# A change to a kernel

A Trainium2 kernel in Tile. Each change is traced through the code before it is run; then its result is given, and at the end why.

## The inputs

The reference program's inputs, by name, type and shape:

~~~text
x: float32 [64, 128, 256]
ctx_1024: float32 [64, 128, 256]
mask_BxSxS2_ik1: int32 [64, 128, 128]
L0_attn_W_attn: float32 [256, 768]
L0_attn_b_attn: float32 [768]
L0_attn_W_proj: float32 [256, 256]
L0_attn_b_proj: float32 [256]
L0_attn_bias_table: float32 [32, 16]
L0_xattn_Wq: float32 [256, 256]
L0_xattn_Wk: float32 [256, 256]
L0_xattn_Wv: float32 [256, 256]
L0_xattn_Wo: float32 [256, 256]
L0_ffn_w_gate: float32 [704, 256]
L0_ffn_w_up: float32 [704, 256]
L0_ffn_w_down: float32 [256, 704]
~~~

## The kernel

This version passes the check below. Parts that the changes do not touch are left out, as marked.

~~~python
import math
from contextlib import ExitStack
import concourse.bass as bass
import concourse.tile as tile
from concourse import mybir
from concourse.masks import make_identity
from concourse._compat import with_exitstack
F32 = mybir.dt.float32
F32R = mybir.dt.float32r
BF16 = mybir.dt.bfloat16
F16 = mybir.dt.float16
I32 = mybir.dt.int32
AF = mybir.ActivationFunctionType
ALU = mybir.AluOpType
AX = mybir.AxisListType
P = 128
NB, T, C = 64, 128, 256
H, DK = 16, 16
NBUCKET = 32
FF = 704
QB = 16
GB = 2
GT = GB * T
NG = NB // GB
HB = 4
NEG = -(2.0**100)
EPS = 1e-5
BELOW_ONE = 1.0 - 2.0**-24
ROUND_C = 1.5 * 2.0**22
EXP_BITS = 0x7F800000
WB = 88
NKD = 6
ET = mybir.EngineType
LIFT = 3.96875
QKI = {"aq": False, "ak": False, "ck": True, "cq": True}
YP = False
MAN = True
REC = None
PERIOD = 1e9
TIMES = None
BANK = {
    "a.tp": "f1", "d.tp": "f1", "f.tp": "f1", "aq": "pm", "ak": "pm", "ck": "pm", "cq": "pm", "av": "pm", "cv": "pm",
    "sa0": "sa0", "sa1": "sa1", "sa2": "sa0", "sa3": "sa1", "sb0": "sb0", "sb1": "sb1", "sb2": "sb0", "sb3": "sb1",
    "y0": "yp", "y1": "yp", "g": "f0", "u": "f1", "t0": "f0", "t1": "f1", "dn": "f0",
}
BUFS = {
    "hf": 2, "am": 2, "rc": 2, "xn": 1, "st": 1, "lna": 1, "lnd": 1, "lnf": 1, "xT": 2, "xTf": 1, "parts": 2, "rest": 1,
    "dd": 8, "neg": 2, "junk": 2, "two": 2, "twoT": 2, "pr": 2, "ph": 3, "pl": 3, "rden": 2, "y": 2, "yT": 1, "xg": 5,
    "cg": 1, "mg": 1, "nm": 2, "hT": 1, "hE": 1, "ln": 2,
}
NV = 2
NROW = 6 * DK
NST = 4
@with_exitstack
def kernel_body(
    ctx: ExitStack,
    tc: tile.TileContext,
    x, cx, mask, wq1, wk1, wv1, bq1, bk1, bv1, wp1, bp1, table, onehot, flip,
    wq2, wk2, wv2, wo2, w_gate, w_up, w_down, out,
):
    nc = tc.nc
    PSUM = bass.MemoryType.PSUM
    DRAM = bass.MemoryType.DRAM
    const = ctx.enter_context(tc.tile_pool(name="const", bufs=1))
    psum = ctx.enter_context(tc.tile_pool(name="psum", bufs=1, space=PSUM))
    io = ctx.enter_context(tc.tile_pool(name="io", bufs=2))
    act = ctx.enter_context(tc.tile_pool(name="act", bufs=2))
    att = ctx.enter_context(tc.tile_pool(name="att", bufs=2))
    ff = ctx.enter_context(tc.tile_pool(name="ff", bufs=1))
    small = ctx.enter_context(tc.tile_pool(name="small", bufs=4))
    dram = ctx.enter_context(tc.tile_pool(name="dram", bufs=4, space=DRAM))
    def bank(use, name):
        return psum.tile([P, 512], F32, tag=BANK.get(use, use), name=name)
    def mm_tile(name):
        return bank("pm", name)
    ident = const.tile([P, P], F32, name="ident")
    make_identity(nc, ident)
    ident_b = const.tile([P, P], BF16, name="ident_b")
    nc.vector.tensor_copy(ident_b, ident)
    ident_r = const.tile([P, P], F32R, name="ident_r")
    nc.vector.tensor_copy(ident_r, ident)
    nident_b = const.tile([P, P], BF16, name="nident_b")
    nc.vector.tensor_scalar(nident_b, ident, -1.0, None, ALU.mult)
    lift = const.tile([P, 1], F32, name="lift")
    nc.vector.memset(lift, LIFT)
    mhalf = const.tile([P, GB], F32, name="mhalf")
    nc.vector.memset(mhalf, -0.5)
    def split(dst_h, dst_l, src):
        nc.scalar.copy(dst_h, src)
        nc.vector.tensor_tensor(dst_l, src, dst_h.bitcast(F32), ALU.subtract)
    def load_w(src, name, scale=None):
        st = ff.tile([P, 2, C], F32, tag="hf", bufs=BUFS["hf"], name=f"{name}_st")
        nc.sync.dma_start(st, src.rearrange("(c p) n -> p c n", p=P))
        if scale is not None:
            nc.vector.tensor_scalar(st, st, scale, None, ALU.mult)
        w = const.tile([P, 2, 2, C], F32R, name=name)
        split(w[:, 0], w[:, 1], st)
        return w
    def load_rows(pool, src, name, **kw):
        t = pool.tile([P, src.shape[1]], F32, name=name, **kw)
        nc.sync.dma_start(t, src.to_broadcast([P, src.shape[1]]))
        return t
    def load_flat(src, name):
        t = const.tile(list(src.shape), F32, name=name)
        nc.sync.dma_start(t, src)
        return t
    bq1_sb, bk1_sb = load_flat(bq1, "bq1_sb"), load_flat(bk1, "bk1_sb")
    nc.vector.tensor_scalar(bq1_sb, bq1_sb, 1.0 / math.sqrt(DK), None, ALU.mult)
    bias_q = const.tile([P, H, T], BF16, name="bias_q")
    bias_k = const.tile([P, 2, H, T], F32R, name="bias_k")
    wgu = const.tile([P, 2, 2, 2, FF], F32R, name="wgu")
    wd = const.tile([P, 2, NKD, C], F32R, name="wd")
    bvp = const.tile([P, C], F32, name="bvp")
    qst, kst = [], []
    for i in range(NST):
        qst.append(const.tile([P, H, T], BF16, name=f"qst{i}"))
        kst.append(const.tile([P, H, T], BF16, name=f"kst{i}"))
    pick = const.tile([P, 2 * H], BF16, name="pick")
    nc.gpsimd.memset(pick, 0.0)
    nc.vector.tensor_copy(pick[NROW:], ident[NROW:, NROW:])
    for i in range(NST):
        for a in range(2):
            sel = pick[NROW:, a * H : (a + 1) * H].unsqueeze(2).to_broadcast([2 * H, H, T])
            if a == 0:
                nc.vector.tensor_copy(kst[i][NROW:], sel)
            else:
                nc.vector.tensor_tensor(kst[i][NROW:], kst[i][NROW:], sel, ALU.add)
    vt = {}
    for kind in "ac":
        vt[kind] = [const.tile([P, GB, H, 3 * DK + 1], BF16, name=f"v_{kind}{i}") for i in range(NV)]
        for t in vt[kind]:
            nc.gpsimd.memset(t[:, :, :, 3 * DK :], 1.0)
    class Fp4:
        def __init__(self, src, rows, n, nm, half=False, exact=False):
            self.src, self.rows, self.n, self.nm, self.exact = src, rows, n, nm, exact
            self.f = 0.5 if half else 1.0
        def blk(self, ap):
            return ap.rearrange("p (b k) -> p b k", k=QB)
        def bcast(self, ap):
            return ap.unsqueeze(2).to_broadcast([self.rows, self.n // QB, QB])
        PARTS = [("am", i) for i in range(4)] + [("xn", 0)] + [("rd", i) for i in range(3)] + [("ml", 0), ("ml", 1)]
        def part(self, n, i):
            nm, nb, rows = self.nm, self.n // QB, self.rows
            if (n, i) == ("am", 0):
                self.am = small.tile([P, FF // QB], F32, tag="am" + nm[0].replace("w", "x"), bufs=BUFS["am"], name=f"am_{nm}")[:rows, :nb]
                nc.vector.tensor_reduce(self.am, self.blk(self.src), AX.X, ALU.max, apply_absolute_value=True)
            elif n == "am":
                if i == 1:
                    nc.vector.tensor_scalar(self.am, self.am, self.f / 6.0, 1e-12, ALU.mult, ALU.max)
                elif i == 2:
                    self.rc = small.tile([P, FF // QB], F32, tag="rc" + nm[0].replace("w", "x"), bufs=BUFS["rc"], name=f"rc_{nm}")[:rows, :nb]
                    nc.vector.reciprocal(self.rc, self.am)
                elif not self.exact:
                    nc.vector.tensor_scalar(self.rc, self.rc, self.f * BELOW_ONE, None, ALU.mult)
            elif n == "xn":
                self.xn = ff.tile([P, FF], F32, tag="xn", bufs=BUFS["xn"], name=f"xn_{nm}")[:rows, : self.n]
                if self.exact:
                    nc.vector.tensor_tensor(self.blk(self.xn), self.blk(self.src), self.bcast(self.rc), ALU.mult)
                    nc.vector.tensor_scalar(self.xn, self.xn, BELOW_ONE, None, ALU.mult)
                    nc.vector.tensor_scalar(self.xn.bitcast(I32), self.xn.bitcast(I32), 1, None, ALU.bitwise_or)
                else:
                    nc.gpsimd.tensor_tensor(self.blk(self.xn), self.blk(self.src), self.bcast(self.rc), ALU.mult)
            elif n == "rd":
                if i == 0:
                    self.st = ff.tile([P, FF], F32, tag="st", bufs=BUFS["st"], name=f"st_{nm}")[:rows, : self.n]
                    nc.vector.tensor_scalar(self.st.bitcast(I32), self.xn.bitcast(I32), EXP_BITS, None, ALU.bitwise_and)
                elif i == 1:
                    nc.vector.tensor_scalar(self.st, self.st, 1.0, ROUND_C, ALU.max, ALU.mult)
                else:
                    nc.vector.tensor_tensor(self.xn, self.xn, self.st, ALU.add)
            elif i == 0:
                nc.gpsimd.tensor_tensor(self.xn, self.xn, self.st, ALU.subtract)
            else:
                nc.gpsimd.tensor_tensor(self.blk(self.src), self.blk(self.xn), self.bcast(self.am), ALU.mult)
        def all(self):
            for n, i in self.PARTS:
                self.part(n, i)
    def dense(dst, lhs, rhs, nk=2, first=True, last=True):
        n = 0
        for i in range(nk):
            for a, b in ((0, 0), (0, 1), (1, 0)):
                nc.tensor.matmul(dst, lhs(a, i), rhs(b, i), start=(first and n == 0), stop=(last and n == 3 * nk - 1), skip_group_check=True)
                n += 1
    class Norm:
        def __init__(self, g, kind, ps):
            self.g, self.kind, self.nm, self.ps = g, kind, f"{kind}{g.gi}", ps
        def stats(self):
            src = self.g.xg
            st = small.tile([P, GB, 6], F32, tag="bn", bufs=BUFS["ln"], name=f"bn_{self.nm}")
            self.mv = small.tile([P, GB, 2], F32, tag="mv" + self.kind, bufs=BUFS["ln"], name=f"mv_{self.nm}")
            self.rs = small.tile([P, GB], F32, tag="rs" + self.kind, bufs=BUFS["ln"], name=f"rs_{self.nm}")
            for b in range(GB):
                nc.vector.bn_stats(st[:, b], src[:, b])
            self.st = st
        def moments(self):
            for b in range(GB):
                nc.vector.bn_aggr(self.mv[:, b], self.st[:, b])
        def variance(self):
            nc.vector.tensor_scalar(self.rs, self.mv[:, :, 1], EPS, None, ALU.add)
        def power(self):
            nc.gpsimd.tensor_tensor(self.rs, self.rs, mhalf, ALU.pow)
        def shift(self):
            self.sh = small.tile([P, GB], F32, tag="sh" + self.kind, bufs=BUFS["ln"], name=f"sh_{self.nm}")
            nc.vector.scalar_tensor_tensor(self.sh, self.mv[:, :, 0], -1.0, self.rs, ALU.mult, ALU.mult)
        def scale(self):
            tag = "ln" + self.kind
            self.ln = act.tile([P, GB, C], F32, tag=tag, bufs=BUFS[tag], name=f"ln_{self.nm}")
            for b in range(GB):
                nc.scalar.activation(
                    self.ln[:, b], self.g.xg[:, b], AF.Identity, bias=self.sh[:, b : b + 1], scale=self.rs[:, b : b + 1]
                )
        def turn(self):
            self.tp = bank(self.ps, f"tp_{self.nm}").rearrange("p (c t) -> p c t", c=2)
            for b in range(GB):
                for c in range(2):
                    nc.tensor.transpose(self.tp[:, c, b * T : (b + 1) * T], self.ln[:, b, c * P : (c + 1) * P], ident)
        def high(self):
            tag = "xTf" if self.kind == "f" else "xT"
            self.T = act.tile([P, 2, 2, GT], F32R, tag=tag, bufs=BUFS[tag], name=f"xT_{self.nm}")
            nc.scalar.copy(self.T[:, 0], self.tp)
        def low(self):
            nc.vector.tensor_tensor(self.T[:, 1], self.tp, self.T[:, 0].bitcast(F32), ALU.subtract)
        def steps(self, first="bn ag ep pow sh ln tp hi lo"):
            k = self.kind
            fs = dict(bn=self.stats, ag=self.moments, ep=self.variance, pow=self.power, sh=self.shift, ln=self.scale, tp=self.turn, hi=self.high, lo=self.low)
            return [(f"{k}.{n}", fs[n]) for n in first.split()]
    class Heads:
        def __init__(self, g, kind, srcT, w, bias=None):
            self.g, self.kind, self.nm, self.srcT, self.w, self.bias = g, kind, f"{kind}{g.gi}", srcT, w, bias
            self.order = (2, 1, 0) if kind[1] == "k" else (0, 1, 2)
# ... lines 231 to 241 left out
        def flat(self, i):
            return self.parts[:, :, self.order[i]].rearrange("p b t k -> p b (t k)")
        def part(self, i):
            if i == 0:
                self.parts = act.tile([P, GB, 3, 2, T], BF16, tag="parts", bufs=BUFS["parts"], name=f"parts_{self.nm}")
            if self.bias is None:
                nc.scalar.copy(self.flat(i), self.pp.rearrange("p b t k -> p b (t k)"))
            else:
                for t in range(2):
                    nc.scalar.activation(
                        self.parts[:, :, self.order[i], t], self.pp[:, :, t], AF.Identity, bias=self.bias[:, t : t + 1]
                    )
        def take(self, i):
            nc.tensor.matmul(
                self.pp.rearrange("p b t k -> p b (t k)"), nident_b, self.flat(i),
                start=False, stop=(i == 1), skip_group_check=True,
            )
        def rest(self):
            self.r = act.tile([P, GB, 2, T], F32, tag="rest", bufs=BUFS["rest"], name=f"rest_{self.nm}")
# ... lines 261 to 270 left out
        def mid(self):
            nc.scalar.copy(self.flat(1), self.r.rearrange("p b t k -> p b (t k)"))
        def low(self):
            nc.gpsimd.tensor_tensor(self.flat(2), self.r.rearrange("p b t k -> p b (t k)"), self.flat(1), ALU.subtract)
        def store(self, b):
            if b == 0:
                self.dd = dram.tile([GB, 3, C, T], BF16, tag="dd", bufs=BUFS["dd"], name=f"dd_{self.nm}")
            nc.sync.dma_start(
                self.dd[b].rearrange("a (t p) k -> p (a t) k", p=P), self.parts[:, b].rearrange("p a t k -> p (a t) k")
            )
        def steps(self):
            if QKI[self.kind]:
                fs = [("mm", self.product), ("p0", lambda: self.part(0)), ("n1", lambda: self.take(0)),
                      ("p1", lambda: self.part(1)), ("n2", lambda: self.take(1)), ("p2", lambda: self.part(2))]
            else:
                fs = [("mm", self.product), ("p0", lambda: self.part(0)), ("r", self.rest), ("p1", self.mid), ("p2", self.low)]
            fs += [("st0", lambda: self.store(0)), ("st1", lambda: self.store(1))]
            return [(f"{self.kind}.{n}", f) for n, f in fs]
    class Values:
        def __init__(self, g, kind, srcT, w):
            self.g, self.kind, self.nm, self.srcT, self.w = g, kind, f"{kind}{g.gi}", srcT, w
            self.v = vt[kind[0]][g.gi % NV]
        def product(self):
            self.vp = bank(self.kind, f"vp_{self.nm}").rearrange("p (b n) -> p b n", b=GB)
            srcT = self.srcT()
            for b in range(GB):
                dense(
                    self.vp[:, b], lambda a, i: srcT[:, a, i, b * T : (b + 1) * T], lambda a, i: self.w[:, a, i],
                    first=(b == 0), last=False,
                )
        def part(self, i):
            nc.scalar.copy(self.v[:, :, :, i * DK : (i + 1) * DK], self.vp.rearrange("p b (h d) -> p b h d", d=DK))
        def take(self, i):
            for b in range(GB):
                nc.tensor.matmul(
                    self.vp[:, b], nident_b, self.v[:, b, :, i * DK : (i + 1) * DK],
                    start=False, stop=(i == 1 and b == GB - 1), skip_group_check=True,
                )
        def steps(self):
            fs = [("mm", self.product), ("p0", lambda: self.part(0)), ("n1", lambda: self.take(0)),
                  ("p1", lambda: self.part(1)), ("n2", lambda: self.take(1)), ("p2", lambda: self.part(2))]
            return [(f"{self.kind}.{n}", f) for n, f in fs]
    class Attention:
        def __init__(self, g, kind, b):
            self.g, self.kind, self.b, self.nm = g, kind, b, f"{kind}{g.gi}_{b}"
            self.pr, self.ph, self.pl = {}, {}, {}
        def load(self, which):
            slot = count[which] % NST
            count[which] += 1
            src = self.g.heads[self.kind + which].dd[self.b].rearrange("a (d h) k -> (a d) (h k)", h=H)
            if which == "q":
                st = self.q = qst[slot]
            else:
                st = self.k = kst[slot]
            row = 0
            for n in (3, 2, 1):
                dst = st[row : row + n * DK].rearrange("r h k -> r (h k)")
                nc.sync.dma_start(dst, src[: n * DK] if which == "q" else src[(3 - n) * DK :])
                row += n * DK
        def scores(self, g):
            self.sa = bank(f"sa{g}", f"sa_{self.nm}_{g}").rearrange("p (r k) -> p r k", r=HB)
            for r in range(HB):
                h = g * HB + r
                nc.tensor.matmul(
                    self.sa[:, r], self.q[:NROW, h], self.k[:NROW, h], start=(r == 0),
                    stop=(self.kind == "a" and r == HB - 1), skip_group_check=True,
                )
            if self.kind == "c":
# ... lines 339 to 344 left out
        def maxima(self, g):
            if g == 0:
                self.neg = small.tile([P, H], F32, tag="neg", bufs=BUFS["neg"], name=f"neg_{self.nm}")
# ... lines 348 to 351 left out
            for r in range(HB):
                h = g * HB + r
                junk = att.tile([P, T], BF16, tag="junk", bufs=BUFS["junk"], name=f"junk_{self.nm}_{h}")
# ... lines 355 to 358 left out
        def two_parts(self):
            self.two = small.tile([P, 2, H], BF16, tag="two", bufs=BUFS["two"], name=f"two_{self.nm}")
            nc.vector.tensor_scalar(self.two[:, 0], self.neg, -1.0, None, ALU.mult)
        def two_low(self):
            nc.vector.scalar_tensor_tensor(self.two[:, 1], self.neg, -1.0, self.two[:, 0], ALU.mult, ALU.subtract)
        def turn_max(self):
            self.tm = self.sas[H // HB - 1].rearrange("p r k -> p (r k)").bitcast(BF16)[: 2 * H, :P]
            nc.tensor.transpose(self.tm, self.two.rearrange("p a h -> p (a h)"), ident_b)
        def copy_max(self):
            self.twoT = small.tile([2 * H, P], BF16, tag="twoT", bufs=BUFS["twoT"], name=f"twoT_{self.nm}")
            nc.scalar.copy(self.twoT, self.tm)
        def spread_max(self):
            nc.sync.dma_start(self.q[NROW:], self.twoT.unsqueeze(1).to_broadcast([2 * H, H, T]))
        def scores_t(self, g):
# ... lines 373 to 378 left out
            if self.kind == "a":
                for a in range(2):
                    nc.tensor.matmul(sb, ident_r, bias_k[:, a, hs], start=False, stop=(a == 1), skip_group_check=True)
            else:
                nc.tensor.matmul(
                    sb, self.g.mask[:, self.b], ident_b.unsqueeze(1).to_broadcast([P, HB, T]),
                    start=False, stop=True, skip_group_check=True,
                )
        def exponent(self, g):
            self.pr[g] = att.tile([P, HB, T], F32, tag="pr", bufs=BUFS["pr"], name=f"pr_{self.nm}_{g}")
            nc.scalar.activation(self.pr[g], self.sb[g], AF.Exp, bias=lift)
        def high(self, g):
            self.ph[g] = att.tile([P, HB, T], F16, tag="ph", bufs=BUFS["ph"], name=f"ph_{self.nm}_{g}")
            nc.scalar.copy(self.ph[g], self.pr[g])
        def low(self, g):
            self.pl[g] = att.tile([P, HB, T], F16, tag="pl", bufs=BUFS["pl"], name=f"pl_{self.nm}_{g}")
            nc.gpsimd.tensor_tensor(self.pl[g], self.pr[g], self.ph[g], ALU.subtract)
        def sums(self, o):
            HH = H // 2
            self.yb = bank(f"y{o}", f"yp_{self.nm}_{o}")
            self.y = self.yb[:, : HH * (3 * DK + 1)].rearrange("p (h n) -> p h n", h=HH)
            n = 0
            for g in (2 * o, 2 * o + 1):
                for r in range(HB):
                    h = g * HB + r
                    for p in (self.ph[g], self.pl[g]):
                        nc.tensor.matmul(
                            self.y[:, h - o * HH], p[:, r], self.g.vals[self.kind].v[:, self.b, h],
                            start=(n == 0), stop=(n == 2 * HH - 1), skip_group_check=True,
                        )
                        n += 1
        def weigh(self, o):
            HH = H // 2
            rden = small.tile([P, HH], F32, tag="rden", bufs=BUFS["rden"], name=f"rden_{self.nm}_{o}")
            nc.vector.reciprocal(rden, self.y[:, :, 3 * DK])
            self.yo = att.tile([P, HH, DK], F32, tag="y", bufs=BUFS["y"], name=f"y_{self.nm}_{o}")
            nc.vector.tensor_reduce(
                self.yo, self.y[:, :, : 3 * DK].rearrange("p h (c d) -> p h d c", c=3), AX.X, ALU.add
            )
            self.rden = rden
        def over_sum(self, o):
            rden = self.rden
            HH = H // 2
            (nc.gpsimd if YP else nc.vector).tensor_tensor(self.yo, self.yo, rden.unsqueeze(2).to_broadcast([P, HH, DK]), ALU.mult)
        def turn(self, o):
            nc.tensor.transpose(self.yb[:, :P], self.yo.rearrange("p h d -> p (h d)"), ident)
        def turn_high(self, o):
            if o == 0:
                self.yT = att.tile([P, 2, 2, T], F32R, tag="yT", bufs=BUFS["yT"], name=f"yT_{self.nm}")
            nc.scalar.copy(self.yT[:, 0, o], self.yb[:, :P])
        def turn_low(self, o):
            nc.vector.tensor_tensor(self.yT[:, 1, o], self.yb[:, :P], self.yT[:, 0, o].bitcast(F32), ALU.subtract)
        def project(self):
            w = wp1_sb if self.kind == "a" else wo2_sb
            self.po = self.yb[:, C : 2 * C]
            dense(self.po, lambda a, i: self.yT[:, a, i], lambda a, i: w[:, a, i])
        def add(self):
            x = self.g.xg[:, self.b]
            nc.vector.tensor_tensor(x, self.po, x, ALU.add)
        def steps(self):
            fs = [("lq", lambda: self.load("q")), ("lk", lambda: self.load("k"))]
            for g in range(H // HB):
                fs += [(f"sa{g}", lambda g=g: self.scores(g)), (f"mx{g}", lambda g=g: self.maxima(g))]
            fs += [("tw0", self.two_parts), ("tw1", self.two_low), ("tm", self.turn_max), ("tw", self.copy_max), ("bc", self.spread_max)]
            for g in range(H // HB):
                fs += [(f"sb{g}", lambda g=g: self.scores_t(g)), (f"ex{g}", lambda g=g: self.exponent(g)),
                       (f"ph{g}", lambda g=g: self.high(g)), (f"pl{g}", lambda g=g: self.low(g))]
            for o in range(2):
                fs += [(f"av{o}", lambda o=o: self.sums(o)), (f"cb{o}", lambda o=o: self.weigh(o)), (f"cm{o}", lambda o=o: self.over_sum(o)),
                       (f"yt{o}", lambda o=o: self.turn(o)), (f"yh{o}", lambda o=o: self.turn_high(o)),
                       (f"yl{o}", lambda o=o: self.turn_low(o))]
            fs += [("po", self.project), ("ad", self.add)]
            return [(f"{self.kind}{self.b}.{n}", f) for n, f in fs]
    class Feed:
        def __init__(self, g, b):
            self.g, self.b, self.nm = g, b, f"{g.gi}_{b}"
            self.gp, self.up = {}, {}
        def mat(self, half, m):
            bk = bank("gu"[m], f"{'gu'[m]}p{self.nm}_{half}")[:, : FF // 2]
            (self.gp, self.up)[m][half] = bk
            nn = slice(half * (FF // 2), (half + 1) * (FF // 2))
            xT = self.g.norms["f"].T
            dense(bk, lambda a, i: xT[:, a, i, self.b * T : (self.b + 1) * T], lambda a, i: wgu[:, a, i, m, nn])
        def gate(self, half):
            if half == 0:
                self.hf = ff.tile([P, FF], F32, tag="hf", bufs=BUFS["hf"], name=f"hf{self.nm}")
                self.q = Fp4(self.hf, P, FF, f"h{self.nm}", half=True)
            nn = slice(half * (FF // 2), (half + 1) * (FF // 2))
            nc.scalar.activation(self.hf[:, nn], self.gp[half], AF.Tanh, scale=0.5)
        def gated(self, half):
            nn = slice(half * (FF // 2), (half + 1) * (FF // 2))
            nc.vector.scalar_tensor_tensor(self.hf[:, nn], self.hf[:, nn], 1.0, self.gp[half], ALU.add, ALU.mult)
        def both(self, half):
            nn = slice(half * (FF // 2), (half + 1) * (FF // 2))
            nc.vector.tensor_tensor(self.hf[:, nn], self.up[half], self.hf[:, nn], ALU.mult)
        def turn(self, part):
            k0, k1 = ((0, 4), (4, NKD))[part]
            self.tp = getattr(self, "tp", {})
            tp = self.tp[part] = bank(f"t{part}", f"ht{self.nm}_{part}")
            for kt in range(k0, k1):
                kn = min(P, FF - kt * P)
                nc.tensor.transpose(tp[:kn, (kt - k0) * T : (kt - k0 + 1) * T], self.hf[:, kt * P : kt * P + kn], ident)
        def turn_high(self, part):
            tp = self.tp[part]
            if part == 0:
                self.hT = ff.tile([P, 2, NKD - 1, T], F32R, tag="hT", bufs=BUFS["hT"], name=f"hT{self.nm}")
                nc.scalar.copy(self.hT[:, 0, :4], tp.rearrange("p (k t) -> p k t", t=T))
            else:
                self.hE = ff.tile([P, T], F32R, tag="hE", bufs=BUFS["hE"], name=f"hE{self.nm}")
                nc.scalar.copy(self.hT[:, 0, 4], tp[:, :T])
                nc.scalar.copy(self.hE[:64], tp[:64, T : 2 * T])
        def turn_low(self, part):
            tp = self.tp[part]
            if part == 0:
                nc.vector.tensor_tensor(
                    self.hT[:, 1, :4], tp.rearrange("p (k t) -> p k t", t=T), self.hT[:, 0, :4].bitcast(F32), ALU.subtract
                )
            else:
                nc.vector.tensor_tensor(self.hT[:, 1, 4], tp[:, :T], self.hT[:, 0, 4].bitcast(F32), ALU.subtract)
                nc.vector.tensor_tensor(self.hE[64:], tp[:64, T : 2 * T], self.hE[:64].bitcast(F32), ALU.subtract)
        def down(self):
            self.po = bank("dn", f"dp{self.nm}")[:, :C]
            terms = [(self.hT[:, a, i], wd[:, w, i]) for i in range(NKD - 1) for a, w in ((0, 0), (0, 1), (1, 0))]
            terms += [(self.hE, wd[:, 0, NKD - 1]), (self.hE, wd[:, 1, NKD - 1])]
            for n, (l, r) in enumerate(terms):
                nc.tensor.matmul(self.po, l, r, start=(n == 0), stop=(n == len(terms) - 1))
        def add(self):
            x = self.g.xg[:, self.b]
            nc.vector.tensor_tensor(x, self.po, x, ALU.add)
        def q_steps(self):
            return [(f"{n}{i}", lambda n=n, i=i: self.q.part(n, i)) for n, i in Fp4.PARTS]
        def steps(self):
            fs = []
            for h in range(2):
                fs += [(f"g{h}", lambda h=h: self.mat(h, 0)), (f"th{h}", lambda h=h: self.gate(h)),
                       (f"gt{h}", lambda h=h: self.gated(h)), (f"u{h}", lambda h=h: self.mat(h, 1)),
                       (f"bo{h}", lambda h=h: self.both(h))]
            fs += self.q_steps()
            for p in range(2):
                fs += [(f"t{p}", lambda p=p: self.turn(p)), (f"hi{p}", lambda p=p: self.turn_high(p)),
                       (f"lo{p}", lambda p=p: self.turn_low(p))]
            fs += [("dn", self.down), ("ad", self.add)]
            return [(f"f{self.b}.{n}", f) for n, f in fs]
    class Group:
        def __init__(self, gi):
            self.gi, self.bs = gi, slice(gi * GB, (gi + 1) * GB)
            self.norms = {"a": Norm(self, "a", "a.tp"), "d": Norm(self, "d", "d.tp"), "f": Norm(self, "f", "f.tp")}
            na, nd = self.norms["a"], self.norms["d"]
            self.heads = {
                "aq": Heads(self, "aq", lambda: na.T, wq1_sb, bq1_sb), "ak": Heads(self, "ak", lambda: na.T, wk1_sb, bk1_sb),
                "ck": Heads(self, "ck", lambda: self.cT, wk2_sb), "cq": Heads(self, "cq", lambda: nd.T, wq2_sb),
            }
            self.vals = {"a": Values(self, "av", lambda: na.T, wv1_sb), "c": Values(self, "cv", lambda: self.cT, wv2_sb)}
            self.att = [Attention(self, k, b) for k in "ac" for b in range(GB)]
            self.feed = [Feed(self, b) for b in range(GB)]
        def load(self):
            self.xg = io.tile([P, GB, C], F32, tag="xg", bufs=BUFS["xg"], name=f"xg{self.gi}")
            nc.sync.dma_start(self.xg, x[self.bs].rearrange("b t d -> t b d"))
        def bias(self):
            nc.gpsimd.tensor_tensor(self.xg, self.xg, bvp.unsqueeze(1).to_broadcast([P, GB, C]), ALU.add)
        def load_ctx(self):
            self.cg = io.tile([P, 2, GT], F32, tag="cg", bufs=BUFS["cg"], name=f"cg{self.gi}")
            nc.sync.dma_start(self.cg, cx[self.gi].rearrange("c p t -> p c t"))
        def ctx_high(self):
            self.cT = act.tile([P, 2, 2, GT], F32R, tag="xT", bufs=BUFS["xT"], name=f"xT_c{self.gi}")
            nc.scalar.copy(self.cT[:, 0], self.cg)
        def ctx_low(self):
            nc.gpsimd.tensor_tensor(self.cT[:, 1], self.cg, self.cT[:, 0].bitcast(F32), ALU.subtract)
        def load_mask(self):
            self.mg = io.tile([P, GB, T], I32, tag="mg", bufs=BUFS["mg"], name=f"mg{self.gi}")
            nc.sync.dma_start(self.mg, mask[self.bs].rearrange("b t s -> t b s"))
        def mask_out(self):
            self.mask = act.tile([P, GB, T], BF16, tag="nm", bufs=BUFS["nm"], name=f"nm{self.gi}")
            nc.vector.tensor_scalar(self.mask, self.mg, 0.0, NEG, ALU.is_equal, ALU.mult)
        def quant(self):
            ln = self.norms["f"].ln
            self.q = Fp4(ln.rearrange("p b d -> p (b d)"), P, GB * C, f"x{self.gi}")
            self.q.part("am", 0)
        def store(self):
            nc.sync.dma_start(out[self.bs].rearrange("b t d -> t b d"), self.xg)
        def steps(self):
            fs = [("xg", self.load)] + self.norms["a"].steps() + self.heads["aq"].steps() + self.heads["ak"].steps()
            fs += self.vals["a"].steps() + [("a.bv", self.bias)]
            fs += [("cg", self.load_ctx), ("c.hi", self.ctx_high), ("c.lo", self.ctx_low), ("mg", self.load_mask), ("nm", self.mask_out)]
            fs += self.heads["ck"].steps() + self.vals["c"].steps()
            fs += self.att[0].steps() + self.att[1].steps() + self.norms["d"].steps() + self.heads["cq"].steps()
            fs += self.att[2].steps() + self.att[3].steps()
            fs += self.norms["f"].steps("bn ag ep pow sh ln")
            fs += [("x.am0", self.quant)] + [(f"x.{n}{i}", lambda n=n, i=i: self.q.part(n, i)) for n, i in Fp4.PARTS[1:]]
            fs += self.norms["f"].steps("tp hi lo") + self.feed[0].steps() + self.feed[1].steps() + [("out", self.store)]
            return fs
    tab_sb = small.tile([NBUCKET + 1, H], F32, name="tab_sb", bufs=1)
    nc.scalar.dma_start(tab_sb, table)
    oh_sb = ff.tile([NBUCKET + 1, 2, 256], F32, tag="hf", bufs=BUFS["hf"], name="oh_sb")
    nc.scalar.dma_start(oh_sb, onehot)
    flip_sb = att.tile([P, P], F32, tag="y", bufs=BUFS["y"], name="flip_sb")
    nc.scalar.dma_start(flip_sb, flip)
    line = mm_tile("line")
    nc.tensor.matmul(line[:H, :], tab_sb, oh_sb.rearrange("b o j -> b (o j)"), start=True, stop=True)
    line_sb = ff.tile([H, 2, 256], F32, tag="hf", bufs=BUFS["hf"], name="line_sb")
    nc.vector.tensor_copy(line_sb.rearrange("h o j -> h (o j)"), line[:H, :])
    line_d = dram.tile([H, 2, 256], F32, name="line_d", bufs=1)
    nc.scalar.dma_start(line_d, line_sb)
    for o in range(2):
        for g in range(H // HB):
            rev = ff.tile([P, HB, T], F32, tag="hf", bufs=BUFS["hf"], name=f"rev{o}{g}")
            src = bass.AP(
                tensor=line_d.tensor,
                offset=line_d.offset + g * HB * 512 + o * 256,
                ap=[[1, P], [512, HB], [1, T]],
            )
            nc.scalar.dma_start(rev, src)
            fp = mm_tile(f"fl{o}{g}")
            nc.tensor.matmul(fp, flip_sb, rev.rearrange("p g t -> p (g t)"), start=True, stop=True)
            fp = fp.rearrange("p (g t) -> p g t", g=HB)
            hs = slice(g * HB, (g + 1) * HB)
            if o == 0:
                nc.scalar.copy(bias_q[:, hs], fp)
            else:
                split(bias_k[:, 0, hs], bias_k[:, 1, hs], fp)
    def prep_ffn():
        for m, src in ((0, w_gate), (1, w_up)):
            for a0 in range(0, 8, 2):
                wn = ff.tile([P, FF], F32, tag="hf", bufs=BUFS["hf"], name=f"wn{m}{a0}")[:WB, : 2 * C]
                w3 = wn.rearrange("p (a k) -> p a k", a=2)
                nc.scalar.dma_start(
                    w3, src[a0 * WB : (a0 + 2) * WB].rearrange("(a p) k -> p a k", p=WB)
                )
                Fp4(wn, WB, 2 * C, f"w{m}{a0}", exact=True).all()
                tp = mm_tile(f"wt{m}{a0}").rearrange("p (k a n) -> p k a n", k=2, a=2)
                for a in range(2):
                    for k in range(2):
                        nc.tensor.transpose(tp[:, k, a, :WB], w3[:, a, k * P : (k + 1) * P], ident[:WB, :WB])
                for a in range(2):
                    nn = slice((a0 + a) * WB, (a0 + a + 1) * WB)
                    split(wgu[:, 0, :, m, nn], wgu[:, 1, :, m, nn], tp[:, :, a, :WB])
        nc.vector.memset(wd[64:, 1, NKD - 1].bitcast(F32), 0.0)
        for a in range(2):
            wn = ff.tile([P, FF], F32, tag="hf", bufs=BUFS["hf"], name=f"wnd{a}")
            nc.scalar.dma_start(wn, w_down[a * P : (a + 1) * P])
            Fp4(wn, P, FF, f"wd{a}", exact=True).all()
            nn = slice(a * P, (a + 1) * P)
            for kt in range(NKD):
                kn = min(P, FF - kt * P)
                tp = mm_tile(f"wdt{a}{kt}")[:kn, :P]
                nc.tensor.transpose(tp, wn[:, kt * P : kt * P + kn], ident)
                split(wd[:kn, 0, kt, nn], wd[:kn, 1, kt, nn], tp)
                if kn < P:
                    nc.scalar.copy(wd[64:, 0, kt, nn], tp)
    wq1_sb = load_w(wq1, "wq1_sb", 1.0 / math.sqrt(DK))
    wk1_sb, wv1_sb = load_w(wk1, "wk1_sb"), load_w(wv1, "wv1_sb")
    def bias_out():
        bv = small.tile([P, 2], F32, bufs=1, name="bv_sb")
        nc.scalar.dma_start(bv, bv1)
        wf = ff.tile([P, 2, C], F32, tag="hf", bufs=BUFS["hf"], name="wp_f")
        nc.sync.dma_start(wf, wp1.rearrange("(c p) n -> p c n", p=P))
        bp = load_rows(att, bp1, "bp_sb", tag="y", bufs=BUFS["y"])
        tp = mm_tile("bvp_ps")[:, :C]
        for c in range(2):
            nc.tensor.matmul(
                tp, bv[:, c : c + 1].to_broadcast([P, P]), wf[:, c], start=(c == 0), stop=(c == 1)
            )
        nc.vector.tensor_tensor(bvp, tp, bp, ALU.add)
    bias_out()
    wp1_sb = load_w(wp1, "wp1_sb")
    wk2_sb, wv2_sb = load_w(wk2, "wk2_sb"), load_w(wv2, "wv2_sb")
    wq2_sb, wo2_sb = load_w(wq2, "wq2_sb", 1.0 / math.sqrt(DK)), load_w(wo2, "wo2_sb")
    prep_ffn()
    count = {"q": 0, "k": 0}
    events = []
    for gi in range(NG):
        for n, (key, f) in enumerate(Group(gi).steps()):
            events.append(((TIMES[key] if TIMES else n) + gi * PERIOD, gi, n, key, f))
    events.sort(key=lambda e: e[:3])
    with tc.manual_schedule() if MAN else ExitStack():
        for t, gi, n, key, f in events:
            if REC is not None:
                REC(gi, key, nc)
            f()
    if REC is not None:
        REC(-1, None, nc)
def _buckets():
    import numpy as np
    max_exact = NBUCKET // 2
    hot = np.zeros((NBUCKET + 1, 255), np.float32)
    for j in range(255):
        d = j - 127
        if d < 0:
            hot[NBUCKET, j] = 1.0
            continue
        b = d
        if d >= max_exact:
            b = max_exact + int(math.log(d / max_exact) / math.log(128 / max_exact) * (NBUCKET - max_exact))
        hot[min(b, NBUCKET - 1), j] = 1.0
    both = np.zeros((NBUCKET + 1, 2, 256), np.float32)
    both[:, 0, :255] = hot[:, ::-1]
    both[:, 1, :255] = hot
    return both
def _by_dim(w):
    return w.reshape(w.shape[:-1] + (H, DK)).swapaxes(-1, -2).reshape(w.shape)
# ... lines 679 to 706 left out
def kernel(**inputs):
# ... lines 708 to 712 left out
    for name, a in _layout({k: _np.asarray(v) for k, v in inputs.items()}).items():
        a = _np.ascontiguousarray(a)
        arrays[f"in_{name}_dram"] = a
        args.append(nc.dram_tensor(f"in_{name}_dram", a.shape, mybir.dt.from_np(a.dtype), kind="ExternalInput").ap())
    args.append(nc.dram_tensor("out_0_dram", (NB, T, C), F32, kind="ExternalOutput").ap())
# ... lines 718 to 722 left out
~~~

## The check

Each version is built for the chip and then run in the instruction-level simulator with its race detector on. The run must end, and the outputs must be finite and agree with the reference within bounds. A version can fail by a data race, a semaphore race, a deadlock, NaN or inf, wrong values, a read of memory that it has not written, or a refusal by the build. The simulator fills memory that was never written with NaN and refuses most reads of bytes that still belong to an earlier tile. Tile gives a tile its slot at its first write; tiles of one tag take their slots in the order in which the code first writes them, while other ready work may be reordered; a deadlock over slots is found when the kernel is built. The race detector takes semaphore waits and drains, with what follows from them, as order. Queue order serves between TensorE's matmuls and transposes, except in the row-tile case below; on another engine it does not order a compute instruction's write after an earlier compute instruction's read, whatever the distance. It also counts as data races, when nothing orders them, two engines on one PSUM bank and 32-partition quadrant, reads included; two matmuls from different row tiles of one tiling mode into one bank and quadrant; and two Pool instructions in which different Q7 cores both read or both write the same 16 partitions, the cores being counted from each operand's start partition. A wait on an engine's compute instruction covers its earlier compute instructions. Most reads of SBUF or PSUM bytes last written under another tensor's name are refused, padding included.

## Change 1, to the kernel above

~~~diff
--- before.py
+++ after.py
@@ -41,13 +41,16 @@
 BANK = {
     "a.tp": "f1", "d.tp": "f1", "f.tp": "f1", "aq": "pm", "ak": "pm", "ck": "pm", "cq": "pm", "av": "pm", "cv": "pm",
     "sa0": "sa0", "sa1": "sa1", "sa2": "sa0", "sa3": "sa1", "sb0": "sb0", "sb1": "sb1", "sb2": "sb0", "sb3": "sb1",
-    "y0": "yp", "y1": "yp", "g": "f0", "u": "f1", "t0": "f0", "t1": "f1", "dn": "f0",
+    "y0": "yp", "y1": "yp", "w": "f0", "g": "f0", "u": "f1", "t0": "f0", "t1": "f1", "dn": "f0",
 }
 BUFS = {
     "hf": 2, "am": 2, "rc": 2, "xn": 1, "st": 1, "lna": 1, "lnd": 1, "lnf": 1, "xT": 2, "xTf": 1, "parts": 2, "rest": 1,
     "dd": 8, "neg": 2, "junk": 2, "two": 2, "twoT": 2, "pr": 2, "ph": 3, "pl": 3, "rden": 2, "y": 2, "yT": 1, "xg": 5,
     "cg": 1, "mg": 1, "nm": 2, "hT": 1, "hE": 1, "ln": 2,
 }
+BANKSET = ("f0", "f1", "sa0", "sa1", "sb0", "sb1", "yp", "pm")
+BANKS = {}
+CUR = [None]
 NV = 2
 NROW = 6 * DK
 NST = 4
@@ -70,7 +73,7 @@
     small = ctx.enter_context(tc.tile_pool(name="small", bufs=4))
     dram = ctx.enter_context(tc.tile_pool(name="dram", bufs=4, space=DRAM))
     def bank(use, name):
-        return psum.tile([P, 512], F32, tag=BANK.get(use, use), name=name)
+        return psum.tile([P, 512], F32, tag=BANKS.get(CUR[0], BANK.get(use, use)), name=name)
     def mm_tile(name):
         return bank("pm", name)
     ident = const.tile([P, P], F32, name="ident")
@@ -88,8 +91,14 @@
     def split(dst_h, dst_l, src):
         nc.scalar.copy(dst_h, src)
         nc.vector.tensor_tensor(dst_l, src, dst_h.bitcast(F32), ALU.subtract)
+    stages = [(ff, "hf"), (act, "lnd"), (ff, "xn"), (act, "lnf"), (ff, "st"), (act, "rest"), (ff, "hf"), (att, "pr"), (att, "pr")]
+    staged = [0]
+    def stage(shape, name):
+        pool, tag = stages[staged[0] % len(stages)]
+        staged[0] += 1
+        return pool.tile(shape, F32, tag=tag, bufs=BUFS[tag], name=name)
     def load_w(src, name, scale=None):
-        st = ff.tile([P, 2, C], F32, tag="hf", bufs=BUFS["hf"], name=f"{name}_st")
+        st = stage([P, 2, C], f"{name}_st")
         nc.sync.dma_start(st, src.rearrange("(c p) n -> p c n", p=P))
         if scale is not None:
             nc.vector.tensor_scalar(st, st, scale, None, ALU.mult)
@@ -118,13 +127,14 @@
     pick = const.tile([P, 2 * H], BF16, name="pick")
     nc.gpsimd.memset(pick, 0.0)
     nc.vector.tensor_copy(pick[NROW:], ident[NROW:, NROW:])
-    for i in range(NST):
-        for a in range(2):
-            sel = pick[NROW:, a * H : (a + 1) * H].unsqueeze(2).to_broadcast([2 * H, H, T])
-            if a == 0:
-                nc.vector.tensor_copy(kst[i][NROW:], sel)
-            else:
-                nc.vector.tensor_tensor(kst[i][NROW:], kst[i][NROW:], sel, ALU.add)
+    for a in range(2):
+        sel = pick[NROW:, a * H : (a + 1) * H].unsqueeze(2).to_broadcast([2 * H, H, T])
+        if a == 0:
+            nc.vector.tensor_copy(kst[0][NROW:], sel)
+        else:
+            nc.vector.tensor_tensor(kst[0][NROW:], kst[0][NROW:], sel, ALU.add)
+    for i in range(1, NST):
+        nc.sync.dma_start(kst[i][NROW:], kst[0][NROW:])
     vt = {}
     for kind in "ac":
         vt[kind] = [const.tile([P, GB, H, 3 * DK + 1], BF16, name=f"v_{kind}{i}") for i in range(NV)]
@@ -313,7 +323,7 @@
     class Attention:
         def __init__(self, g, kind, b):
             self.g, self.kind, self.b, self.nm = g, kind, b, f"{kind}{g.gi}_{b}"
-            self.pr, self.ph, self.pl = {}, {}, {}
+            self.pr, self.ph, self.pl, self.yb, self.y, self.yo, self.rden = {}, {}, {}, {}, {}, {}, {}
         def load(self, which):
             slot = count[which] % NST
             count[which] += 1
@@ -395,42 +405,42 @@
             nc.gpsimd.tensor_tensor(self.pl[g], self.pr[g], self.ph[g], ALU.subtract)
         def sums(self, o):
             HH = H // 2
-            self.yb = bank(f"y{o}", f"yp_{self.nm}_{o}")
-            self.y = self.yb[:, : HH * (3 * DK + 1)].rearrange("p (h n) -> p h n", h=HH)
+            self.yb[o] = bank(f"y{o}", f"yp_{self.nm}_{o}")
+            y = self.y[o] = self.yb[o][:, : HH * (3 * DK + 1)].rearrange("p (h n) -> p h n", h=HH)
             n = 0
             for g in (2 * o, 2 * o + 1):
                 for r in range(HB):
                     h = g * HB + r
                     for p in (self.ph[g], self.pl[g]):
                         nc.tensor.matmul(
-                            self.y[:, h - o * HH], p[:, r], self.g.vals[self.kind].v[:, self.b, h],
+                            y[:, h - o * HH], p[:, r], self.g.vals[self.kind].v[:, self.b, h],
                             start=(n == 0), stop=(n == 2 * HH - 1), skip_group_check=True,
                         )
                         n += 1
         def weigh(self, o):
             HH = H // 2
             rden = small.tile([P, HH], F32, tag="rden", bufs=BUFS["rden"], name=f"rden_{self.nm}_{o}")
-            nc.vector.reciprocal(rden, self.y[:, :, 3 * DK])
-            self.yo = att.tile([P, HH, DK], F32, tag="y", bufs=BUFS["y"], name=f"y_{self.nm}_{o}")
+            nc.vector.reciprocal(rden, self.y[o][:, :, 3 * DK])
+            self.yo[o] = att.tile([P, HH, DK], F32, tag="y", bufs=BUFS["y"], name=f"y_{self.nm}_{o}")
             nc.vector.tensor_reduce(
-                self.yo, self.y[:, :, : 3 * DK].rearrange("p h (c d) -> p h d c", c=3), AX.X, ALU.add
+                self.yo[o], self.y[o][:, :, : 3 * DK].rearrange("p h (c d) -> p h d c", c=3), AX.X, ALU.add
             )
-            self.rden = rden
+            self.rden[o] = rden
         def over_sum(self, o):
-            rden = self.rden
+            rden = self.rden[o]
             HH = H // 2
-            (nc.gpsimd if YP else nc.vector).tensor_tensor(self.yo, self.yo, rden.unsqueeze(2).to_broadcast([P, HH, DK]), ALU.mult)
+            (nc.gpsimd if YP else nc.vector).tensor_tensor(self.yo[o], self.yo[o], rden.unsqueeze(2).to_broadcast([P, HH, DK]), ALU.mult)
         def turn(self, o):
-            nc.tensor.transpose(self.yb[:, :P], self.yo.rearrange("p h d -> p (h d)"), ident)
+            nc.tensor.transpose(self.yb[o][:, :P], self.yo[o].rearrange("p h d -> p (h d)"), ident)
         def turn_high(self, o):
             if o == 0:
                 self.yT = att.tile([P, 2, 2, T], F32R, tag="yT", bufs=BUFS["yT"], name=f"yT_{self.nm}")
-            nc.scalar.copy(self.yT[:, 0, o], self.yb[:, :P])
+            nc.scalar.copy(self.yT[:, 0, o], self.yb[o][:, :P])
         def turn_low(self, o):
-            nc.vector.tensor_tensor(self.yT[:, 1, o], self.yb[:, :P], self.yT[:, 0, o].bitcast(F32), ALU.subtract)
+            nc.vector.tensor_tensor(self.yT[:, 1, o], self.yb[o][:, :P], self.yT[:, 0, o].bitcast(F32), ALU.subtract)
         def project(self):
             w = wp1_sb if self.kind == "a" else wo2_sb
-            self.po = self.yb[:, C : 2 * C]
+            self.po = self.yb[1][:, C : 2 * C]
             dense(self.po, lambda a, i: self.yT[:, a, i], lambda a, i: w[:, a, i])
         def add(self):
             x = self.g.xg[:, self.b]
@@ -567,28 +577,83 @@
             fs += [("x.am0", self.quant)] + [(f"x.{n}{i}", lambda n=n, i=i: self.q.part(n, i)) for n, i in Fp4.PARTS[1:]]
             fs += self.norms["f"].steps("tp hi lo") + self.feed[0].steps() + self.feed[1].steps() + [("out", self.store)]
             return fs
+    class Weight:
+        def __init__(self, m, i):
+            self.m, self.i, self.nm, self.tps = m, i, f"w{m}{i}", {}
+        def load(self):
+            wn = ff.tile([P, FF], F32, tag="hf", bufs=BUFS["hf"], name=f"wn{self.nm}")
+            if self.m < 2:
+                self.wn = wn[:WB, : 2 * C]
+                self.w3 = self.wn.rearrange("p (a k) -> p a k", a=2)
+                src = (w_gate, w_up)[self.m]
+                nc.sync.dma_start(
+                    self.w3, src[2 * self.i * WB : 2 * (self.i + 1) * WB].rearrange("(a p) k -> p a k", p=WB)
+                )
+                self.q = Fp4(self.wn, WB, 2 * C, self.nm, exact=True)
+            else:
+                self.wn = wn
+                nc.sync.dma_start(wn, w_down[self.i * P : (self.i + 1) * P])
+                self.q = Fp4(wn, P, FF, self.nm, exact=True)
+        def kts(self, part):
+            return range(4) if part == 0 else range(4, NKD)
+        def turn(self, part):
+            if self.m < 2:
+                tp = self.tps[part] = bank("w", f"wt{self.nm}").rearrange("p (k a n) -> p k a n", k=2, a=2)
+                for a in range(2):
+                    for k in range(2):
+                        nc.tensor.transpose(tp[:, k, a, :WB], self.w3[:, a, k * P : (k + 1) * P], ident[:WB, :WB])
+                return
+            tp = self.tps[part] = bank("w", f"wt{self.nm}_{part}")
+            for kt in self.kts(part):
+                kn = min(P, FF - kt * P)
+                nc.tensor.transpose(tp[:kn, (kt % 4) * P : (kt % 4 + 1) * P], self.wn[:, kt * P : kt * P + kn], ident)
+        def rooms(self, part):
+            if self.m < 2:
+                for a in range(2):
+                    nn = slice((2 * self.i + a) * WB, (2 * self.i + a + 1) * WB)
+                    yield wgu[:, 0, :, self.m, nn], wgu[:, 1, :, self.m, nn], self.tps[part][:, :, a, :WB]
+            else:
+                nn = slice(self.i * P, (self.i + 1) * P)
+                for kt in self.kts(part):
+                    kn = min(P, FF - kt * P)
+                    yield wd[:kn, 0, kt, nn], wd[:kn, 1, kt, nn], self.tps[part][:kn, (kt % 4) * P : (kt % 4 + 1) * P]
+        def high(self, part):
+            for h, l, src in self.rooms(part):
+                nc.scalar.copy(h, src)
+            if self.m == 2 and part == 1:
+                nc.scalar.copy(wd[64:, 0, NKD - 1, self.i * P : (self.i + 1) * P], self.tps[part][:64, P : 2 * P])
+        def low(self, part):
+            for h, l, src in self.rooms(part):
+                nc.vector.tensor_tensor(l, src, h.bitcast(F32), ALU.subtract)
+        def steps(self):
+            fs = [("ld", self.load)] + [(f"{n}{i}", lambda n=n, i=i: self.q.part(n, i)) for n, i in Fp4.PARTS if (n, i) != ("am", 3)]
+            for p in range(1 if self.m < 2 else 2):
+                fs += [(f"t{p}", lambda p=p: self.turn(p)), (f"hi{p}", lambda p=p: self.high(p)), (f"lo{p}", lambda p=p: self.low(p))]
+            return [(f"{self.nm}.{n}", f) for n, f in fs]
     tab_sb = small.tile([NBUCKET + 1, H], F32, name="tab_sb", bufs=1)
     nc.scalar.dma_start(tab_sb, table)
-    oh_sb = ff.tile([NBUCKET + 1, 2, 256], F32, tag="hf", bufs=BUFS["hf"], name="oh_sb")
+    oh_sb = stage([NBUCKET + 1, 2, 256], "oh_sb")
     nc.scalar.dma_start(oh_sb, onehot)
     flip_sb = att.tile([P, P], F32, tag="y", bufs=BUFS["y"], name="flip_sb")
     nc.scalar.dma_start(flip_sb, flip)
     line = mm_tile("line")
     nc.tensor.matmul(line[:H, :], tab_sb, oh_sb.rearrange("b o j -> b (o j)"), start=True, stop=True)
-    line_sb = ff.tile([H, 2, 256], F32, tag="hf", bufs=BUFS["hf"], name="line_sb")
+    line_sb = stage([H, 2, 256], "line_sb")
     nc.vector.tensor_copy(line_sb.rearrange("h o j -> h (o j)"), line[:H, :])
     line_d = dram.tile([H, 2, 256], F32, name="line_d", bufs=1)
     nc.scalar.dma_start(line_d, line_sb)
+    wq1_sb = load_w(wq1, "wq1_sb", 1.0 / math.sqrt(DK))
+    wk1_sb, wv1_sb = load_w(wk1, "wk1_sb"), load_w(wv1, "wv1_sb")
     for o in range(2):
         for g in range(H // HB):
-            rev = ff.tile([P, HB, T], F32, tag="hf", bufs=BUFS["hf"], name=f"rev{o}{g}")
+            rev = stage([P, HB, T], f"rev{o}{g}")
             src = bass.AP(
                 tensor=line_d.tensor,
                 offset=line_d.offset + g * HB * 512 + o * 256,
                 ap=[[1, P], [512, HB], [1, T]],
             )
             nc.scalar.dma_start(rev, src)
-            fp = mm_tile(f"fl{o}{g}")
+            fp = psum.tile([P, 512], F32, tag=BANKSET[o * (H // HB) + g], name=f"fl{o}{g}")
             nc.tensor.matmul(fp, flip_sb, rev.rearrange("p g t -> p (g t)"), start=True, stop=True)
             fp = fp.rearrange("p (g t) -> p g t", g=HB)
             hs = slice(g * HB, (g + 1) * HB)
@@ -596,41 +661,10 @@
                 nc.scalar.copy(bias_q[:, hs], fp)
             else:
                 split(bias_k[:, 0, hs], bias_k[:, 1, hs], fp)
-    def prep_ffn():
-        for m, src in ((0, w_gate), (1, w_up)):
-            for a0 in range(0, 8, 2):
-                wn = ff.tile([P, FF], F32, tag="hf", bufs=BUFS["hf"], name=f"wn{m}{a0}")[:WB, : 2 * C]
-                w3 = wn.rearrange("p (a k) -> p a k", a=2)
-                nc.scalar.dma_start(
-                    w3, src[a0 * WB : (a0 + 2) * WB].rearrange("(a p) k -> p a k", p=WB)
-                )
-                Fp4(wn, WB, 2 * C, f"w{m}{a0}", exact=True).all()
-                tp = mm_tile(f"wt{m}{a0}").rearrange("p (k a n) -> p k a n", k=2, a=2)
-                for a in range(2):
-                    for k in range(2):
-                        nc.tensor.transpose(tp[:, k, a, :WB], w3[:, a, k * P : (k + 1) * P], ident[:WB, :WB])
-                for a in range(2):
-                    nn = slice((a0 + a) * WB, (a0 + a + 1) * WB)
-                    split(wgu[:, 0, :, m, nn], wgu[:, 1, :, m, nn], tp[:, :, a, :WB])
-        nc.vector.memset(wd[64:, 1, NKD - 1].bitcast(F32), 0.0)
-        for a in range(2):
-            wn = ff.tile([P, FF], F32, tag="hf", bufs=BUFS["hf"], name=f"wnd{a}")
-            nc.scalar.dma_start(wn, w_down[a * P : (a + 1) * P])
-            Fp4(wn, P, FF, f"wd{a}", exact=True).all()
-            nn = slice(a * P, (a + 1) * P)
-            for kt in range(NKD):
-                kn = min(P, FF - kt * P)
-                tp = mm_tile(f"wdt{a}{kt}")[:kn, :P]
-                nc.tensor.transpose(tp, wn[:, kt * P : kt * P + kn], ident)
-                split(wd[:kn, 0, kt, nn], wd[:kn, 1, kt, nn], tp)
-                if kn < P:
-                    nc.scalar.copy(wd[64:, 0, kt, nn], tp)
-    wq1_sb = load_w(wq1, "wq1_sb", 1.0 / math.sqrt(DK))
-    wk1_sb, wv1_sb = load_w(wk1, "wk1_sb"), load_w(wv1, "wv1_sb")
     def bias_out():
         bv = small.tile([P, 2], F32, bufs=1, name="bv_sb")
         nc.scalar.dma_start(bv, bv1)
-        wf = ff.tile([P, 2, C], F32, tag="hf", bufs=BUFS["hf"], name="wp_f")
+        wf = stage([P, 2, C], "wp_f")
         nc.sync.dma_start(wf, wp1.rearrange("(c p) n -> p c n", p=P))
         bp = load_rows(att, bp1, "bp_sb", tag="y", bufs=BUFS["y"])
         tp = mm_tile("bvp_ps")[:, :C]
@@ -643,17 +677,21 @@
     wp1_sb = load_w(wp1, "wp1_sb")
     wk2_sb, wv2_sb = load_w(wk2, "wk2_sb"), load_w(wv2, "wv2_sb")
     wq2_sb, wo2_sb = load_w(wq2, "wq2_sb", 1.0 / math.sqrt(DK)), load_w(wo2, "wo2_sb")
-    prep_ffn()
+    nc.vector.memset(wd[64:, 1, NKD - 1].bitcast(F32), 0.0)
     count = {"q": 0, "k": 0}
     events = []
     for gi in range(NG):
         for n, (key, f) in enumerate(Group(gi).steps()):
             events.append(((TIMES[key] if TIMES else n) + gi * PERIOD, gi, n, key, f))
+    for wi, w in enumerate([Weight(m, i) for i in range(4) for m in (0, 1)] + [Weight(2, i) for i in range(2)]):
+        for n, (key, f) in enumerate(w.steps()):
+            events.append((TIMES[key] if TIMES else -1e9 + 100 * wi + n, -1, n, key, f))
     events.sort(key=lambda e: e[:3])
     with tc.manual_schedule() if MAN else ExitStack():
         for t, gi, n, key, f in events:
             if REC is not None:
                 REC(gi, key, nc)
+            CUR[0] = key
             f()
     if REC is not None:
         REC(-1, None, nc)
~~~

### Trace

1. The diff in order.
 - BANK gains "w": "f0". BANKSET (eight tags), BANKS = {} and CUR = [None] are new, and bank() looks up BANKS first.
 - load_w takes its staging tile from stage(), which cycles hf, lnd, xn, lnf, st, rest, hf, pr, pr.
 - kst[1..3] rows 96..127 come by DMA from kst[0], instead of Vector writes.
 - Attention keeps yb, y, yo, rden as dicts keyed by o.
 - Class Weight replaces prep_ffn, with steps as events, loads on sync and transposes in f0.
 - oh_sb, line_sb, rev and wp_f use stage(). The wq1/wk1/wv1 loads move before the rev loop, and fl tiles take one BANKSET tag each.
 - The wd memset moves ahead of the events. Weight events are sorted in front, and CUR[0] = key is set per event.

2. bank(). BANKS stays empty, so `BANKS.get(CUR[0], BANK.get(use, use))` returns the old tag for any key. The tags remain f0, f1, sa0, sa1, sb0, sb1, yp, pm: eight tags at bufs=1 of one 2 KiB bank each, which is exactly PSUM's eight banks. BANKSET adds no ninth.

3. stage() calls run by hand: 0 oh_sb hf, 1 line_sb lnd, 2 wq1 xn, 3 wk1 lnf, 4 wv1 st, 5 rev00 rest, 6 rev01 hf, 7 rev02 pr, 8 rev03 pr, 9 rev10 hf, 10 rev11 lnd, 11 rev12 xn, 12 rev13 lnf, 13 wp_f st, 14 wp1 rest, 15 wk2 hf, 16 wv2 pr, 17 wq2 pr, 18 wo2 hf. Pools match the tags' existing users: hf, xn, st in ff; lnd, lnf, rest in act; pr in att. Each staged tile is at most 2048 B per partition. xn, st and hf have 2816 B users (FF·4), lnd, lnf, rest and pr have 2048 B users, so no slot grows.

4. Can a single slot cycle? Take lnd: line_sb is last read by `nc.scalar.dma_start(line_d, line_sb)`, before rev11 is written, and nothing that line_sb needs comes from rev11. Take xn: wq1's staging ends in its split, before rev12. In rest, rev00 ends in the bias_q copy before wp1. The flip_sb tile holds one of two y slots and bp takes the other. Every lifetime ends in code before its tag's next claimant, so the code order is itself a valid execution; the wait graph has no cycle there.

5. Staged contents. oh_sb writes 33 rows and the matmul contracts 33 rows; line_sb is written and read on 16 rows; rev and the load_w tiles are fully written over 128 rows and 512 columns. No padding is read under a new name.

6. fl tiles: index o*4+g runs 0..7, f0 to pm. The line tile used pm first; its reader is the line_sb copy, on which rev13 itself depends through line_d, so pm is free when fl13 is written. For o = 1 `split` has Scalar copy and then Vector subtract, and the Vector input dst_h is the Scalar output, so the two readers of one bank are ordered by data as well as by Tile's bank tracking.

7. kst. kst[0] is built by tensor_copy and then an add, on rows 96..127, from pick. Then `nc.sync.dma_start(kst[i][NROW:], kst[0][NROW:])` for i = 1, 2, 3 copies [32, 16, 128] BF16 with dim 0 as partitions and no cast, so it is legal on the sync queue. Could the DMA run before the add? It reads the add's output, a tracked dependency. Could the later key loads collide? They write rows 0..47, 48..79 and 80..95 (n = 3, 2, 1 times 16), never 96 up. All four tiles hold rows 96..127 before use.

8. Attention dicts. sums writes yb[o], y[o]; weigh writes rden[o] and yo[o]; over_sum, turn, turn_high, turn_low read the same o. Both o share tag yp with one slot: the o = 0 steps av0..yl0 all precede av1, so the slot is released by yl0. project previously used the last self.yb, o = 1; `self.yb[1][:, C : 2 * C]` is the same tile. Columns 256..511: y[1] uses 8·49 = 392 columns, whose readers (cb1) precede the transpose through yo. The scores, maxima and scores_t lines left out are untouched.

9. Event order. Weight wi sits at -1e9 + 100·wi + n with wi 0..9 and n at most 15; group 0 starts at 0. The weights run whole, one after another, before any group. Weight 0: load n=0, nine Fp4 parts, t0, hi0, lo0. Dropping ("am", 3) with exact=True removes nothing, since that branch is `elif not self.exact`. Tags amx and rcx come from nm[0] "w" replaced by "x", as before.

10. Weight slots under manual_schedule. wn takes hf (two slots): weight 2's load waits for weight 0's transposes, earlier in every queue. xn and st have one slot; weight 1's xn part follows weight 0's ml1 and all else of weight 0. The f0 bank: w00's t0 follows fl00's reader, the bias_q copy; each next t0 or t1 follows the previous lo0 or lo1. Every wait points backwards in a single issue order, so no deadlock arises among the weights.

11. Weight shapes, m < 2. wn[:88, :512]; source rows 176·i to 176·(i+1), i = 0..3, last 528..704. Transposes put [88,128] into tp[:, k, a, :88]. rooms gives wgu[:, 0, :, m, nn], shape [128, 2, 88], against tp[:, :, a, :88], the same, with nn from 0 to 704. Coverage is complete for both m.

12. Weight shapes, m = 2. Part 0 has kt 0..3 at columns 0..511; part 1 has kt 4, 5 at columns 0..127 and 128..255, kn = 64 for kt 5. Is the duplicate right? `wd[64:, 0, NKD - 1, ...]` copies tps[1][:64, P : 2 * P], exactly kt 5. Low writes wd[:64, 1, 5]; the rows 64.. come from the moved memset, which precedes all events. The down matmul therefore reads zeros there, as before. i = 0, 1 covers 256 columns.

13. Engines. low has one PSUM and one SBUF input on Vector, in order after Scalar through h; the Trainium skill's PSUM page limits a Vector instruction to one PSUM tensor input, which holds. Pool touches only SBUF, all from partition 0. Transposes in one bank accumulate nothing, so cleared written bits do no harm. Loads by sync instead of scalar are still HWDGE, with no cast.

14. Riskiest new accesses: the w transposes in f0 and the staging in borrowed tags, both closed by lifetimes that end in code order, and the wd tail, closed by the memset before the events. The lines of manual_schedule's own behaviour are not visible, which leaves a small doubt. No fault stands; the version is forecast to pass.

Verdict before the run: it passes the check (chance of passing: 89 in 100).

### Result

The version passed the check.

## Why change 1 passed

A near version deadlocked:

~~~text
DeadlockException: Deadlock detected!
Tile wnw01_245 (needed by I-246, InstDMACopy from kernel.py::610) is waiting for a slot of tag 'hf' of pool 'ff' (bufs=2); all of that tag's slots are held by wnw00_241, wnw10_243.
If the tiles on a line above must be live at the same time, raise bufs= for their tag or give some of them another tag.
  line 748, in kernel: with tile.TileContext(nc, schedule_with_timeline_sim=True) as tc:
~~~

From that version to this one (the hunks that bear on the fault; 5 others are left out):

~~~diff
--- before.py
+++ after.py
@@ -676,7 +684,7 @@
         for n, (key, f) in enumerate(Group(gi).steps()):
             events.append(((TIMES[key] if TIMES else n) + gi * PERIOD, gi, n, key, f))
-    for w in [Weight(m, i) for i in range(4) for m in (0, 1)] + [Weight(2, i) for i in range(2)]:
+    for wi, w in enumerate([Weight(m, i) for i in range(4) for m in (0, 1)] + [Weight(2, i) for i in range(2)]):
         for n, (key, f) in enumerate(w.steps()):
-            events.append((TIMES[key] if TIMES else -1e9 + n, -1, n, key, f))
+            events.append((TIMES[key] if TIMES else -1e9 + 100 * wi + n, -1, n, key, f))
     events.sort(key=lambda e: e[:3])
     with tc.manual_schedule() if MAN else ExitStack():
~~~

The riskiest place is the order of the weight events. `wn` takes tag `hf` with two slots, there are ten weights, and `events.sort(key=lambda e: e[:3])` fixes the order under `tc.manual_schedule()`.

In the near version the key was `-1e9 + n`, the same for every weight. All ten `ld` steps (n = 0) therefore came first. The list runs w00, w10, w01, so w00 and w10 took both slots and w01's load waited. Their last readers, the transposes in `turn`, need the quantisation first, and on Vector w00's `am1` stood behind w01's `am0`, which waits for that load. The message names exactly this: `wnw01_245` waits for `hf`, held by `wnw00_241` and `wnw10_243`.

Here the key is `-1e9 + 100 * wi + n`. A gate or up weight has 13 steps and a down weight 16, both below 100, so each weight runs whole. The load of the third weight follows the transposes of the first. The one-slot tags `xn` and `st` and the bank `f0` are freed in the same order.

The rule comes from the message and the code: a tile's claim must not be ordered before the release on which its slot depends, if that release itself needs the claim or work that the fixed order holds behind it on an engine. The failure is found while building, so no program reaches a chip.

The trace in hindsight. Steps 9 and 10 decided it: the offset of 100 per weight, n at most 15, and the third load after the first weight's transposes. That is the line on which the near version differs.

Step 4 is false in "rev00 ends in the bias_q copy": the last reader of `rev00` is the matmul into `fp`; the copy reads `fp`. The slot is freed earlier, so its conclusion stands.

Step 14 ranked the `f0` transposes and the staging tags as riskiest, while the shown failure was over `hf` loads, which step 10 had closed. It left the behaviour of `manual_schedule` open; the pass settles that this order builds. Step 8 left the unprinted scores lines aside.

To carry over. When work becomes events sorted by a key under a fixed schedule, write out the sorted order of tile claims and last reads for each tag, and check that with `bufs` slots no claim precedes a release it needs that itself depends on the claim or on work held behind it on an engine.
